# A change to a kernel

A Trainium2 kernel in raw Bass. Each change is traced through the code before it is run; then its result is given, and at the end why.

## The inputs

From the reference program:

~~~python
kernel_name = 'mk_gnn_ffn_d1_gnn_r8_648e0a'
~~~

The reference program's inputs, by name, type and shape:

~~~text
x: float32 [6250, 256]
src: int32 [106250]
dst: int32 [106250]
L0_gnn_Wq: float32 [256, 25]
L0_gnn_bq: float32 [25]
L0_gnn_Wk: float32 [256, 25]
L0_gnn_bk: float32 [25]
L0_ffn_gamma: float32 [256]
L0_ffn_beta: float32 [256]
L0_ffn_Wr: float32 [256, 8]
L0_ffn_br: float32 [8]
L0_ffn_W1: float32 [8, 256, 512]
L0_ffn_b1: float32 [8, 512]
L0_ffn_W2: float32 [8, 512, 256]
L0_ffn_b2: float32 [8, 256]
~~~

## The kernel

This version passes the check below. Parts that the changes do not touch are left out, as marked.

~~~python
import concourse.bass as bass
from concourse import mybir
from contextlib import ExitStack
F32 = mybir.dt.float32
BF16 = mybir.dt.bfloat16
F16 = mybir.dt.float16
I32 = mybir.dt.int32
I16 = mybir.dt.int16
U32 = mybir.dt.uint32
ALU = mybir.AluOpType
ACT = mybir.ActivationFunctionType
X_AXIS = mybir.AxisListType.X
XY_AXIS = mybir.AxisListType.XY
AT_LEAST = "sem-ge"
P = 128
N = 6250
D = 256
S = 25
E_IN = 106250
NE = 8
H = 512
EPS = 1e-5
NT = -(-N // P)
# ... lines 24 to 30 stand in the diff
HP = P // 2
HALF = NT * HP
HCH = CH * HP
BLK = P // 4
NBLK = HALF // BLK
NULL_H = NBLK
KEEP = LAST - HP
G = 4
GE = G * P
NG = -(-E_IN // GE)
# ... lines 41 to 44 left out
ROW = D + 1 + S
W1COLS = D + 1
XSLOTS = 4
PEEL = 2
ITEMS_AFTER = 4
ICOLS = 81
ITEMS = P * ICOLS
# ... lines 52 to 57 left out
MROW = D + 4
ECOLS = CAP // P
LCOLS = NE * ECOLS
FCOLS = 176
XN_BASE = NT * P
# ... lines 63 to 70 stand in the diff
    with ctx:
        def sb(name, shape, dt=F32):
            return ctx.enter_context(nc.sbuf_tensor(name, shape, dt))
        def sem(name):
            return ctx.enter_context(nc.semaphore(name))
# ... lines 76 to 79 left out
        xn_dram = nc.dram_tensor("xn_dram", (XN_ROWS, MROW), F32, kind="Internal").ap()
        acc = sb("acc", [P, NTX, ROW])
# ... lines 82 to 88 left out
        iota8 = sb("iota8", [P, NE])
        ecap = sb("ecap", [P, NE])
        tok = sb("tok", [P, NT])
        vmask = sb("vmask", [P, 1])
# ... lines 93 to 97 left out
        wrg = sb("wrg", [P, 2, NE])
        lbias = sb("lbias", [P, NE])
        gcol = sb("gcol", [P, 2])
        bcol = sb("bcol", [P, 2])
        epsc = sb("epsc", [P, 3])
        arena_b = sb("arena_b", [P, 9816])
# ... lines 104 to 108 left out
        probT = arena_b[:, 8448:9472].rearrange("p (b n) -> p b n", b=2)
        win_node = sb("win_node", [P, 2 * NTX])
        w1s = arena_b[:, 0:2048].rearrange("p (e c h) -> p e c h", e=2, c=2)
        w2s = arena_b[:, 2048:4096].rearrange("p (e c d) -> p e c d", e=2, c=4)
        b2b = arena_b[:, 4096:6144].rearrange("p (e d) -> p e d", e=NE)
        b1c = arena_b[:, 6144:6144 + 4 * NE]
        xrows = arena_b[:, 6400:6400 + 2 * MROW].rearrange("p (k r) -> p k r", k=2)
        xT = arena_b[:, 7000:7512].rearrange("p (c n) -> p c n", c=2)
# ... lines 117 to 123 stand in the diff
        dst16 = arena_a[:, 4500:4500 + 512].bitcast(I16)
        xlT = arena_a[:, 5100:5100 + 512].rearrange("p (b c n) -> p b c n", b=2, c=2)
        diag = arena_a[:, 5700:5700 + 4 * GP].bitcast(BF16).rearrange("p (k q) -> p k q", k=8)
# ... lines 127 to 131 left out
        first = arena_a[:, 10840:10840 + 2 * NG].rearrange("p (k g) -> p k g", k=2)
        stepw = arena_a[:, 11260:11260 + 2 * NG].rearrange("p (k g) -> p k g", k=2)
        gsel = arena_a[:, 11680:11680 + NG]
        g128 = arena_a[:, 11900:11900 + NG]
        zerog = arena_a[:, 12110:12110 + NG]
# ... lines 137 to 167 stand in the diff
        vals = sb("vals", [P, 4, 2])
        icode = arena_a[:, 7530:7530 + 2 * ICOLS].rearrange("p (x c) -> p x c", x=2)
        ivalid = arena_a[:, 7692:7692 + 2 * ICOLS].rearrange("p (x c) -> p x c", x=2)
        ilist = arena_a[0:ICOLS, 7856:7856 + P].bitcast(I16).rearrange("c (x p) -> c x p", x=2)
        n_max = sb("n_max", [1, 1])
        incl_i = sb("incl_i", [1, 2], I32)
# ... lines 174 to 176 left out
        qT = sb("qT", [P, 2, P])
        mask = sb("mask", [P, 2, GE], BF16)
# ... lines 179 to 202 stand in the diff
        zero8 = sb("zero8", [1, NE])
        eend_f = sb("eend_f", [1, NE])
        eend = sb("eend", [1, NE + 1], I32)
# ... lines 206 to 212 left out
        ps = ctx.enter_context(nc.psum_tensor("pb", [P, 8 * 512], F32))
        pb = [ps[:, i * 512:(i + 1) * 512] for i in range(8)]
# ... lines 215 to 226 left out
        s_it = sem("s_it")
        s_idx = [sem(f"s_idx{i}") for i in range(XSLOTS)]
        s_db = [sem(f"s_db{i}") for i in range(XSLOTS)]
        s_g = [sem(f"s_g{i}") for i in range(XSLOTS)]
        s_qs = sem("s_qs"); s_qt = sem("s_qt"); s_qTs = sem("s_qTs"); s_kts = sem("s_kts"); s_mask = sem("s_mask")
        s_sc = sem("s_sc"); s_om = sem("s_om"); s_nb = sem("s_nb")
# ... lines 233 to 239 stand in the diff
        a_st = sem("a_st"); a_mv = sem("a_mv"); a_ln = sem("a_ln"); a_rs = sem("a_rs")
        a_xn = sem("a_xn"); a_tp = sem("a_tp"); a_ev = sem("a_ev"); a_lg = sem("a_lg"); a_df = sem("a_df")
        a_ex = sem("a_ex"); a_as = sem("a_as"); a_pos = sem("a_pos"); a_slot = sem("a_slot")
        a_cnt = sem("a_cnt"); a_tail = sem("a_tail")
        b_w = [sem(f"b_w{i}") for i in range(2)]
        b_c = sem("b_c"); b_lf = sem("b_lf"); b_ln = sem("b_ln"); b_lz = sem("b_lz"); b_lx = sem("b_lx"); b_v = sem("b_v"); b_rl = sem("b_rl"); b_eq = sem("b_eq"); b_ws = sem("b_ws")
# ... lines 246 to 252 left out
        def kept(eng, value, low, high):
            return eng.snap(eng.to_reg(value), donate=True, min_val=low, max_val=high)
        def item_reader(eng, k):
# ... lines 256 to 265 left out
            def tiles(x, a):
                if ("t", x, a) not in known:
                    h = window(x, a)
                    known["t", x, a] = (kept(eng, (h + 1) >> 1, 0, NT), kept(eng, h >> 1, 0, NT))
                return known["t", x, a]
            def group(x, a):
# ... lines 272 to 278 stand in the diff
            else:
                at = bass.ds(c, 1)
            lo = eng.value_load(segl[0:1, at], min_val=0, max_val=ITEMS // 4 - 4)
            hi = eng.value_load(segh[0:1, at], min_val=1, max_val=ITEMS // 4 - 5)
            return lo, hi
        def counter(eng, k):
            known = {}
            def number(a, times=1):
# ... lines 287 to 302 left out
        def x_tiles(ap, lo, n):
            return ap[bass.ds(lo, n * HP), :].rearrange("(t p) d -> p t d", p=HP)
        halves = ((slice(0, HP), 0), (slice(HP, P), HALF))
        @block.sync
        def _(sp):
# ... lines 308 to 336 left out
            sp.wait_ge(s_m0, 1)
            sp.wait_ge(s_kb, NT)
# ... lines 339 to 347 stand in the diff
                number = counter(sp, k)
                _, _, group = item_reader(sp, k)
                for s in range(XSLOTS):
                    sp.wait_ge(s_mask, number(s + 1))
                    sp.sem_inc(tk_s, 1)
                    load_targets(sp, s, group, s + XSLOTS)
                    sp.wait_ge(s_g[s], sp.to_reg(k * (32 * G) + 32 * G))
                    sp.sem_inc(tk_s, 1)
                    load_sources(sp, s, group, s + XSLOTS)
# ... lines 357 to 390 left out
        def _(g):
# ... lines 392 to 427 left out
            g.iota(win2[:, 0, :].rearrange("p (a b) -> p a b", b=2), [[HP, NTX], [HP, 2]], base=0, channel_multiplier=1,
                   allow_small_or_imprecise_dtypes=True).then_inc(s_win, 1)
            g.iota(win2[:, 1, :].rearrange("p (a b) -> p a b", b=2), [[HP, NTX], [0, 2]], base=0, channel_multiplier=1,
# ... lines 431 to 439 stand in the diff
            g.wait_ge(s_edge, 64)
# ... lines 441 to 457 left out
            with g.Fori(0, n_quads) as k:
                number = counter(g, k)
                for j in range(XSLOTS):
                    s = (PEEL + j) % XSLOTS
                    g.wait_ge(s_idx[s], g.to_reg(k * 32 + (32 if j < XSLOTS - PEEL else 64)))
                    g.wait_ge(s_pv, number(PEEL + j + 1))
# ... lines 464 to 467 left out
            g.sem_inc(tk_g, 1)
            g.iota(lnone[:, :].rearrange("p (a b) -> p a b", b=2), [[0, FCOLS // 2], [P, 2]], base=XN_BASE + 1, channel_multiplier=1,
                   allow_small_or_imprecise_dtypes=True).then_inc(b_ln, 1)
            for k in range(2):
                g.dma_start(ybuf[:, k, :], W2[0:1, k * P:(k + 1) * P, :].rearrange("o p d -> p (o d)")).then_inc(b_sc[k], 16)
            def gather_block(listed, taken=None):
                if taken is not None:
                    g.wait_ge(b_xt, taken)
                    g.wait_ge(b_meta, taken)
                g.wait_ge(b_lx, listed)
                g.sem_inc(tk_g, 1)
                for k in range(2):
                    g.indirect_dma_start(
# ... lines 481 to 489 stand in the diff
                lo, hi = expert_ends(g, e)
                landed = g.to_reg(lo * 16 + 16)
# ... lines 492 to 506 left out
        def _(v):
# ... lines 508 to 518 left out
            v.memset(asg[:, :, :], 0.0).then_inc(s_v0, 1)
# ... lines 520 to 522 left out
            v.memset(kc[:, :], 0.0).then_inc(s_v0, 1)
# ... lines 524 to 530 stand in the diff
                    v.bn_stats(st[:, c % 2, u, :], acc[:, c * CH + u, 0:D]).then_inc(s_st, 1)
                v.wait_ge(s_st, CH * (c + 1))
                for u in range(CH):
                    v.bn_aggr(mv[:, c % 2, u, :], st[:, c % 2, u, :]).then_inc(s_mv, 1)
# ... lines 535 to 685 left out
            v.scalar_tensor_tensor(out=krow[:, :, :], in0=krow[:, :, :], scalar=-1.0 / DK, in1=acc[:, 0:NT, W1COLS:ROW],
                                   op0=ALU.mult, op1=ALU.mult).then_inc(s_eng0, 1)
# ... lines 688 to 690 left out
            v.tensor_reduce(nm_all[:, 0:NT], krow[:, :, :], axis=X_AXIS, op=ALU.add).then_inc(s_m0, 1)
# ... lines 692 to 710 stand in the diff
                v.tensor_copy(betas[:, h, :], bcol[:, h:h + 1].to_broadcast([P, P])).then_inc(a_wr, 1)
            v.wait_ge(a_lb, 1)
            v.tensor_tensor(lbias[:, :], pb[3][:, 0:NE], brb[:, :], ALU.add).then_inc(a_wr, 1)
# ... lines 714 to 762 left out
            def quad(k):
                number = counter(v, k)
                window, tiles, _ = item_reader(v, k)
                for j in range(4):
                    a = PEEL + j
# ... lines 768 to 869 stand in the diff
                            v.wait_ge(a_lm, c * PAIRS + i - 3)
# ... lines 871 to 886 stand in the diff
                v.wait_ge(s_acc, v.to_reg(hi * 4 + 3))
                v.sem_inc(tk_v, 1)
                finished(c)
# ... lines 890 to 896 stand in the diff
            n_items = kept(v, n_quads * 4 + PEEL, NG // 2, ITEMS)
            _, tiles, _ = item_reader(v, n_quads)
# ... lines 899 to 916 stand in the diff
            v.wait_ge(a_cnt, 2)
            v.tensor_scalar(nst_f[:, :], cnt_i[:, :], float(ST - 1), None, ALU.add).then_inc(b_v, 1)
# ... lines 919 to 979 left out
        def _(a):
# ... lines 981 to 992 left out
            for j in range(G):
# ... lines 994 to 1002 stand in the diff
                nc.scalar.activation(z, z, ACT.Exp, scale=2.0).then_inc(s_e2, 1)
            def inverse_0(c):
                z = qz[:, c * CH:(c + 1) * CH, :]
                a.wait_ge(s_e2, c + 1)
                nc.scalar.activation(z, z, ACT.Ln, bias=epsc[:, 2:3]).then_inc(s_ln2, 1)
# ... lines 1008 to 1086 left out
            def item(tiles, a_, number, landed):
                copy_q(a_ % XSLOTS, landed)
                copy_qT(number(a_ + 1))
                exponentials(a_ % 2, number(a_ + 1))
                copy_keys_of(tiles, a_ + 1)
                copy_probs(a_ % 2, number(a_ + 1))
            number = counter(a, 0)
# ... lines 1094 to 1096 left out
            def quad(k):
                number = counter(a, k)
                _, tiles, _ = item_reader(a, k)
# ... lines 1100 to 1159 stand in the diff
                for h in range(2):
                    nc.scalar.activation(xT[:, h, :], pb[0][:, h * ST:(h + 1) * ST], ACT.Identity,
                                         bias=bcol[:, h:h + 1], scale=gcol[:, h:h + 1]).then_inc(b_xe, 1)
# ... lines 1163 to 1165 left out
            with a.Fori(0, NE) as e:
                lo, hi = expert_ends(a, e)
# ... lines 1168 to 1181 left out
        def _(pe):
# ... lines 1183 to 1262 left out
            def sums(b, s, done, added):
                pe.wait_ge(s_pts, done)
                pe.wait_ge(s_acc, added)
                for j in range(G):
                    for x_ in range(2):
                        last = mm(sums_bank[b][HP * x_:HP * x_ + HP, 0:W1COLS],
# ... lines 1269 to 1277 stand in the diff
            pe.sem_inc(s_pv, XSLOTS)
            pe.wait_ge(s_m0, 1)
            pe.wait_ge(a_wr, 4)
            for h in range(2):
# ... lines 1282 to 1299 stand in the diff
            item(0, number, first=True)
# ... lines 1301 to 1353 stand in the diff
                    for h in range(2):
                        if k == 1 and h == 0 and taken is not None:
                            pe.wait_ge(b_ys, taken)
# ... lines 1357 to 1359 left out
            def expert(e, b, k):
                lo, hi = expert_ends(pe, e)
# ... lines 1362 to 1403 left out
~~~

## The check

Each version is built for the chip and then run in the instruction-level simulator with its race detector on. The run must end, and the outputs must be finite and agree with the reference within bounds. A version can fail by a data race, a semaphore race, a deadlock, NaN or inf, wrong values, a read of memory that it has not written, or a refusal by the build. The simulator fills memory that was never written with NaN and refuses most reads of bytes that still belong to an earlier tile.

## Change 1, to the kernel above

~~~diff
--- before.py
+++ after.py
@@ -24,7 +24,6 @@
 LAST = N - (NT - 1) * P
 CH = 7
 NCH = NT // CH
-CHROWS = CH * P
 NULL_T = NT
 NTX = NT + 1
 PAD_DST = NT * P - 1
@@ -63,8 +62,14 @@
 XN_ROWS = XN_BASE + ST
 FIRST_PART = 4
 MAXBLK = 2 * N // ST + NE
-CHBLK = 2 * CH
-PAIRS = 2 * CH
+FC = 8
+NF = NT // FC
+NSEG = NF + 1
+LAST_TILES = NT - NF * FC
+FROWS = FC * P
+FHCH = FC * HP
+CHBLK = 2 * FC
+PAIRS = 2 * FC
 OUT_ROWS = N + ST
 def build(nc, x, src, dst, Wq, bq, Wk, bk, gamma, beta, Wr, br, W1, b1, W2, b2, out):
     ctx = ExitStack()
@@ -117,7 +122,7 @@
         hT = arena_b[:, 7600:8624].rearrange("p (m n) -> p m n", m=4)
         ybuf = arena_b[:, 8700:9212].rearrange("p (k d) -> p k d", k=2)
         ysum = arena_b[:, 9300:9812].rearrange("p (k d) -> p k d", k=2)
-        arena_a = sb("arena_a", [P, 12712])
+        arena_a = sb("arena_a", [P, 13228])
         qz = arena_a[:, 0:NT * S].rearrange("p (t s) -> p t s", t=NT)
         rawf = arena_a[:, 1300:1300 + 1024]
         raw_i = arena_a[:, 2400:2400 + 2048].bitcast(I32).rearrange("p (k n) -> p k n", k=2)
@@ -137,31 +142,32 @@
         tail = arena_a[:, 7000:7000 + 2 * MROW].rearrange("p (k r) -> p k r", k=2)
         reach = arena_a[:, 8000:8000 + 2 * NG].rearrange("p (k g) -> p k g", k=2)
         itemidx = arena_a[:, 8500:8500 + ICOLS]
-        xr = arena_a[:, 9100:9100 + CH * D].rearrange("p (u d) -> p u d", u=CH)
-        rows = arena_a[:, 10892:10892 + CH * MROW].rearrange("p (u r) -> p u r", u=CH)
+        xr = arena_a[:, 9100:9100 + FC * D].rearrange("p (u d) -> p u d", u=FC)
+        rows = arena_a[:, 11148:11148 + FC * MROW].rearrange("p (u r) -> p u r", u=FC)
+        xr_last = sb("xr_last", [P, LAST_TILES, D])
         betas = arena_a[:, 12400:12400 + 2 * P].rearrange("p (h n) -> p h n", h=2)
-        xnT = sb("xnT", [P, 2, 2, P])
-        lbase = xnT[:, :, :, :].rearrange("p b c n -> p (b c n)")[:, 0:LCOLS]
+        xnT = arena_b[:, 7424:7424 + 4 * P].rearrange("p (b c n) -> p b c n", b=2, c=2)
+        lbase = arena_b[:, 7424:7424 + LCOLS]
         chthr = sb("chthr", [P, 1])
         chend = sb("chend", [P, 1])
         chi = sb("chi", [P, 1], I32)
         kc = sb("kc", [P, BLK])
-        segf = sb("segf", [1, NCH])
-        segl = sb("segl", [1, NCH], I32)
-        segh = sb("segh", [1, NCH], I32)
-        relcol = arena_b[:, 9704:9704 + CH + 1]
-        cbase = arena_b[:, 9714:9714 + NCH]
+        segf = sb("segf", [1, NSEG])
+        segl = sb("segl", [1, NSEG], I32)
+        segh = sb("segh", [1, NSEG], I32)
+        relcol = arena_b[:, 9704:9704 + FC + 1]
+        cbase = arena_b[:, 9714:9714 + NSEG]
         iota16 = arena_b[:, 9500:9500 + LCOLS // 2].bitcast(I16)
-        ab = sb("ab", [P, 4, P], F16)
-        bb = sb("bb", [P, 4, LCOLS], F16)
+        ab = arena_b[:, 7936:7936 + 2 * P].bitcast(F16).rearrange("p (i n) -> p i n", i=4)
+        bb = arena_b[:, 8448:8448 + 2 * LCOLS].bitcast(F16).rearrange("p (i n) -> p i n", i=4)
         ltok = sb("ltok", [P, LCOLS])
         lflatf = arena_a[:, 0:FCOLS]
         lnone = arena_a[:, FCOLS:2 * FCOLS]
         lflat = arena_a[:, 2 * FCOLS:3 * FCOLS].bitcast(I32)
-        st = sb("st", [P, 2, CH, 6])
-        mv = sb("mv", [P, 2, CH, 2])
-        lnv = sb("lnv", [P, 2, CH])
-        rstd = sb("rstd", [P, 2, CH])
+        st = sb("st", [P, 2, FC, 6])
+        mv = sb("mv", [P, 2, FC, 2])
+        lnv = sb("lnv", [P, 2, FC])
+        rstd = sb("rstd", [P, 2, FC])
         ghl = sb("ghl", [P, 2, 2], I32)
         ghb = sb("ghb", [P, 2, 2], I32)
         span = sb("span", [P, 2, 2], I32)
@@ -179,24 +185,24 @@
         nmo = sb("nmo", [P, 2])
         nbias = sb("nbias", [P, 2])
         alpha = sb("alpha", [P, 2])
-        rl = sb("rl", [P, CH])
-        lg = sb("lg", [P, CH, NE])
-        top = sb("top", [P, CH, NE])
-        topi = sb("topi", [P, CH, NE], U32)
-        idxf = sb("idxf", [P, CH, 2])
-        oh = sb("oh", [P, 2, CH, NE])
-        asg = sb("asg", [P, CH + 1, NE], BF16)
-        tdiff = sb("tdiff", [P, CH])
-        ex = sb("ex", [P, CH])
-        den2 = sb("den2", [P, CH])
-        w0 = sb("w0", [P, CH])
+        rl = sb("rl", [P, FC])
+        lg = sb("lg", [P, FC, NE])
+        top = sb("top", [P, FC, NE])
+        topi = sb("topi", [P, FC, NE], U32)
+        idxf = sb("idxf", [P, FC, 2])
+        oh = sb("oh", [P, 2, FC, NE])
+        asg = sb("asg", [P, FC + 1, NE], BF16)
+        tdiff = sb("tdiff", [P, FC])
+        ex = sb("ex", [P, FC])
+        den2 = sb("den2", [P, FC])
+        w0 = sb("w0", [P, FC])
         ebase = sb("ebase", [P, NE])
-        slotv = sb("slotv", [P, CH, NE])
-        slotp = sb("slotp", [P, 2, CH, NE])
-        slotf = sb("slotf", [P, 2, CH])
-        slots = sb("slots", [P, 2, CH], I32)
-        scol = sb("scol", [P, 2, CH])
-        spart = sb("spart", [P, 2, CH])
+        slotv = sb("slotv", [P, FC, NE])
+        slotp = sb("slotp", [P, 2, FC, NE])
+        slotf = sb("slotf", [P, 2, FC])
+        slots = sb("slots", [P, 2, FC], I32)
+        scol = sb("scol", [P, 2, FC])
+        spart = sb("spart", [P, 2, FC])
         cnt_i = sb("cnt_i", [1, NE], I32)
         nst_i = sb("nst_i", [1, NE], I32)
         nst_f = sb("nst_f", [1, NE])
@@ -233,7 +239,7 @@
         s_ms = sem("s_ms"); s_p = sem("s_p"); s_al = sem("s_al"); s_pt = sem("s_pt"); s_pts = sem("s_pts")
         s_pv = sem("s_pv"); s_acc = sem("s_acc")
         tk_v = sem("tk_v"); tk_a = sem("tk_a"); tk_p = sem("tk_p"); tk_g = sem("tk_g"); tk_s = sem("tk_s")
-        a_x = sem("a_x"); a_o = sem("a_o"); a_rw = sem("a_rw"); a_meta = sem("a_meta"); a_lgd = sem("a_lgd")
+        a_x = sem("a_x"); a_xl = sem("a_xl"); a_xz = sem("a_xz"); a_o = sem("a_o"); a_rw = sem("a_rw"); a_meta = sem("a_meta"); a_lgd = sem("a_lgd")
         a_ab = sem("a_ab"); a_lm = sem("a_lm"); a_ls = sem("a_ls"); a_lv = sem("a_lv")
         s_ch = sem("s_ch"); s_kc = sem("s_kc"); s_seg = sem("s_seg"); s_sg = sem("s_sg"); s_tk = sem("s_tk")
         a_v = sem("a_v"); a_wr = sem("a_wr"); a_lb = sem("a_lb"); a_x2 = sem("a_x2"); a_rl = sem("a_rl")
@@ -272,7 +278,7 @@
                 return kept(eng, (word(x, a) >> (16 * (a % 2) + 7)) & 255, 0, NG - 1)
             return window, tiles, group
         def quad_count(eng):
-            return eng.value_load(segh[0:1, NCH - 1:NCH], min_val=NG // 8, max_val=ITEMS // 4 - 4)
+            return eng.value_load(segh[0:1, NSEG - 1:NSEG], min_val=NG // 8, max_val=ITEMS // 4 - 4)
         def segment(eng, c):
             if isinstance(c, int):
                 at = slice(c, c + 1)
@@ -339,9 +345,11 @@
             sp.wait_ge(s_d16w, 16)
             for s in range(PEEL, XSLOTS):
                 load_targets(sp, s, group, s)
-            sp.dma_start(xr[0:HP, :, :], x_tiles(x, 0, CH)).then_inc(a_x, 16)
-            sp.dma_start(xr[HP:P, :, :], x_tiles(x, HALF, CH)).then_inc(a_x, 16)
-            sp.sem_inc(a_x, 32)
+            sp.wait_ge(a_xz, 1)
+            for rows_of, lo in halves:
+                sp.dma_start(xr[rows_of, :, :], x_tiles(x, lo, FC)).then_inc(a_x, 16)
+            sp.dma_start(xr_last[0:HP, :, :], x_tiles(x, NF * FHCH, LAST_TILES)).then_inc(a_xl, 16)
+            sp.dma_start(xr_last[HP:LAST, 0, :], x[N - KEEP:N, :]).then_inc(a_xl, 16)
             sp.sem_inc(a_rw, 16)
             sp.wait_ge(s_seg, 2)
             def quad(k):
@@ -431,9 +439,9 @@
                    allow_small_or_imprecise_dtypes=True).then_inc(s_win, 1)
             g.iota(iota16[:, :], [[1, LCOLS]], base=0, channel_multiplier=0,
                    allow_small_or_imprecise_dtypes=True).then_inc(s_tk, 1)
-            g.iota(relcol[:, 0:CH], [[P, CH]], base=1, channel_multiplier=1,
+            g.iota(relcol[:, 0:FC], [[P, FC]], base=1, channel_multiplier=1,
                    allow_small_or_imprecise_dtypes=True).then_inc(s_tk, 1)
-            g.iota(cbase[:, :], [[CHROWS, NCH]], base=0, channel_multiplier=0,
+            g.iota(cbase[:, :], [[FROWS, NSEG]], base=0, channel_multiplier=0,
                    allow_small_or_imprecise_dtypes=True).then_inc(s_tk, 1)
             g.iota(chthr[:, :], [[0, 1]], base=CHBLK, channel_multiplier=CHBLK,
                    allow_small_or_imprecise_dtypes=True).then_inc(s_tk, 1)
@@ -481,9 +489,9 @@
                         out=xrows[:, k, :], out_offset=None, in_=xn_dram[:, :],
                         in_offset=bass.IndirectOffsetOnAxis(ap=gidx[:, k:k + 1], axis=0)).then_inc(b_rl, 16)
             g.wait_ge(a_tail, 16 * (5 + NE))
-            g.wait_ge(a_rw, 16 + 16 * NCH)
+            g.wait_ge(a_rw, 16 + 16 * NSEG)
             gather_block(1)
-            g.wait_ge(a_o, 32 * NCH + 16)
+            g.wait_ge(a_o, 32 * NSEG)
             gather_block(2, 1)
             g.wait_ge(b_c, 1)
             def add_rows(e):
@@ -524,7 +532,9 @@
             v.memset(segl[:, :], 0).then_inc(s_v0, 1)
             v.memset(ltok[:, :], 0.0).then_inc(s_v0, 1)
             v.memset(kT[:, NT * P:NTX * P], 0.0).then_inc(s_v0, 1)
+            v.memset(xr_last[96:P, :, :], 0.0).then_inc(a_xz, 1)
             v.sem_inc(s_acc, 2)
+            v.sem_inc(a_ls, 1)
             def statistics_0(c):
                 v.wait_ge(s_x[c], 64 if c == NCH - 1 else 32)
                 for u in range(CH):
@@ -692,19 +702,19 @@
             v.wait_ge(s_m0, 1)
             v.wait_ge(s_kc, 1)
             v.wait_ge(s_v0, 16)
-            v.tensor_copy(segf[:, 0:NCH - 1], pb[7][0:1, 0:NCH - 1]).then_inc(s_sg, 1)
-            v.tensor_copy(segf[:, NCH - 1:NCH], incl_i[:, 0:1]).then_inc(s_sg, 1)
+            v.tensor_copy(segf[:, 0:NF], pb[7][0:1, 0:NF]).then_inc(s_sg, 1)
+            v.tensor_copy(segf[:, NF:NSEG], incl_i[:, 0:1]).then_inc(s_sg, 1)
             v.wait_ge(s_sg, 2)
             v.tensor_scalar(segf[:, 0:1], segf[:, 0:1], 2.0, None, ALU.max).then_inc(s_sg, 1)
-            for c in range(1, NCH):
+            for c in range(1, NSEG):
                 v.wait_ge(s_sg, 2 + c)
                 v.scalar_tensor_tensor(out=segf[:, c:c + 1], in0=segf[:, c - 1:c], scalar=3.0, in1=segf[:, c:c + 1],
                                        op0=ALU.add, op1=ALU.max).then_inc(s_sg, 1)
-            v.wait_ge(s_sg, 2 + NCH)
-            v.tensor_scalar(segl[:, 1:NCH], segf[:, 0:NCH - 1], 1.0, None, ALU.add).then_inc(s_seg, 1)
+            v.wait_ge(s_sg, 2 + NSEG)
+            v.tensor_scalar(segl[:, 1:NSEG], segf[:, 0:NF], 1.0, None, ALU.add).then_inc(s_seg, 1)
             v.tensor_copy(segh[:, :], segf[:, :]).then_inc(s_seg, 1)
             v.wait_ge(s_win, 8)
-            v.tensor_tensor(relcol[:, CH:CH + 1], relcol[:, CH - 1:CH], vmask[:, :], ALU.mult).then_inc(s_tk, 1)
+            v.tensor_tensor(relcol[:, FC:FC + 1], relcol[:, LAST_TILES - 1:LAST_TILES], vmask[:, :], ALU.mult).then_inc(s_tk, 1)
             v.tensor_copy(ebase[:, :], ecap[:, :]).then_inc(a_cnt, 1)
             for h in range(2):
                 v.tensor_scalar(wrg[:, h, :], wr[:, h, :], gcol[:, h:h + 1], None, ALU.mult).then_inc(a_wr, 1)
@@ -768,102 +778,121 @@
                     maximum(a % 2, tiles, a, number)
                     edge_mask((a + 1) % 2, (a + 1) % XSLOTS, window, a + 1, v.to_reg(k * 32 + 32 * ((a + 1) // XSLOTS + 1)))
                     add_sums((a - 1) % 2, tiles, a - 1, number(a + XSLOTS), number(a + 1))
+            def finishing_parts(last):
+                return (range(0, LAST_TILES),) if last else (range(0, FIRST_PART), range(FIRST_PART, FC))
             def finished(c, last=False):
-                t0 = c * CH
-                at = slice(t0, t0 + CH) if last else bass.ds(t0, CH)
-                v.reciprocal(rl[:, :], acc[:, at, D:W1COLS].rearrange("p u o -> p (u o)")).then_inc(a_rl, 1)
-                v.wait_ge(a_x, (c + 1) * 64)
+                t0 = c * FC
+                n = LAST_TILES if last else FC
+                x2 = xr_last if last else xr
+                at = slice(t0, t0 + n) if last else bass.ds(t0, n)
+                v.reciprocal(rl[:, 0:n], acc[:, at, D:W1COLS].rearrange("p u o -> p (u o)")).then_inc(a_rl, 1)
+                if last:
+                    v.wait_ge(a_xl, 32)
+                else:
+                    v.wait_ge(a_x, (c + 1) * 32)
                 v.wait_ge(a_rl, c + 1)
                 v.sem_inc(tk_v, 1)
-                parts = (range(0, FIRST_PART), range(FIRST_PART, CH))
-                for part in parts:
+                parts = finishing_parts(last)
+                def residual(part):
                     for u in part:
                         mine = acc[:, t0 + u, 0:D] if last else acc[:, bass.ds(t0 + u, 1), 0:D].rearrange("p o d -> p (o d)")
-                        v.scalar_tensor_tensor(out=xr[:, u, :], in0=mine, scalar=rl[:, u:u + 1], in1=xr[:, u, :],
+                        v.scalar_tensor_tensor(out=x2[:, u, :], in0=mine, scalar=rl[:, u:u + 1], in1=x2[:, u, :],
                                                op0=ALU.mult, op1=ALU.add).then_inc(a_x2, 1)
+                def statistics(part):
                     for u in part:
-                        v.wait_ge(a_x2, CH * c + u + 1)
-                        v.bn_stats(st[:, 0, u, :], xr[:, u, :]).then_inc(a_st, 1)
-                    v.wait_ge(a_st, CH * c + part[-1] + 1)
+                        v.wait_ge(a_x2, FC * c + u + 1)
+                        v.bn_stats(st[:, 0, u, :], x2[:, u, :]).then_inc(a_st, 1)
+                    v.wait_ge(a_st, FC * c + part[-1] + 1)
                     v.sem_inc(tk_v, 1)
                     for u in part:
                         v.bn_aggr(mv[:, 0, u, :], st[:, 0, u, :]).then_inc(a_mv, 1)
-                v.wait_ge(a_rw, (c + 1) * 16)
-                v.sem_inc(tk_v, 1)
-                for h, part in enumerate(parts):
+                def normalise(h, part):
                     v.wait_ge(a_rs, c * 2 + h + 1)
                     v.sem_inc(tk_v, 1)
                     for u in part:
-                        v.tensor_scalar(rows[:, u, 0:D], xr[:, u, :], mv[:, 0, u, 0:1], rstd[:, 0, u:u + 1],
+                        v.tensor_scalar(rows[:, u, 0:D], x2[:, u, :], mv[:, 0, u, 0:1], rstd[:, 0, u:u + 1],
                                         ALU.subtract, ALU.mult).then_inc(a_xn, 1)
-                v.wait_ge(a_lg, CH * (c + 1))
-                v.tensor_tensor(lg[:, :, :], pb[6][:, 0:CH * NE].rearrange("p (u e) -> p u e", u=CH),
-                                lbias[:, :].unsqueeze(1).to_broadcast([P, CH, NE]), ALU.add).then_inc(a_lgd, 1)
+                residual(parts[0])
+                statistics(parts[0])
+                if not last:
+                    residual(parts[1])
+                v.wait_ge(a_rw, (c + 1) * 16)
+                v.sem_inc(tk_v, 1)
+                normalise(0, parts[0])
+                if not last:
+                    statistics(parts[1])
+                    normalise(1, parts[1])
+                v.wait_ge(a_lg, FC * c + n)
+                v.tensor_tensor(lg[:, 0:n, :], pb[2][:, 0:n * NE].rearrange("p (u e) -> p u e", u=n),
+                                lbias[:, :].unsqueeze(1).to_broadcast([P, n, NE]), ALU.add).then_inc(a_lgd, 1)
             STEPS = 18
             def route(c, last=False):
-                n = [0]
+                n = LAST_TILES if last else FC
+                taken = [0]
                 def step(ins):
                     ins.then_inc(a_v, 1)
-                    n[0] += 1
+                    taken[0] += 1
                 def steps():
-                    return c * STEPS + n[0]
+                    return c * STEPS + taken[0]
                 v.wait_ge(a_lgd, c + 1)
                 v.sem_inc(tk_v, 1)
-                for u in range(CH):
+                for u in range(n):
                     ins = v.max(top[:, u, :], lg[:, u, :])
                 step(ins)
                 v.wait_ge(a_v, steps())
-                v.tensor_tensor(tdiff[:, :], top[:, :, 1], top[:, :, 0], ALU.subtract).then_inc(a_df, 1)
-                for u in range(CH):
+                v.tensor_tensor(tdiff[:, 0:n], top[:, 0:n, 1], top[:, 0:n, 0], ALU.subtract).then_inc(a_df, 1)
+                for u in range(n):
                     ins = v.max_index(topi[:, u, :], top[:, u, :], lg[:, u, :])
                 step(ins)
                 v.wait_ge(a_v, steps())
-                step(v.tensor_copy(idxf[:, :, :], topi[:, :, 0:2]))
+                step(v.tensor_copy(idxf[:, 0:n, :], topi[:, 0:n, 0:2]))
                 v.wait_ge(a_v, steps())
                 for r in range(2):
-                    step(v.tensor_tensor(oh[:, r, :, :], iota8[:, :].unsqueeze(1).to_broadcast([P, CH, NE]),
-                                         idxf[:, :, r:r + 1].to_broadcast([P, CH, NE]), ALU.is_equal))
+                    step(v.tensor_tensor(oh[:, r, 0:n, :], iota8[:, :].unsqueeze(1).to_broadcast([P, n, NE]),
+                                         idxf[:, 0:n, r:r + 1].to_broadcast([P, n, NE]), ALU.is_equal))
                 v.wait_ge(a_v, steps())
-                ins = v.tensor_tensor(asg[:, 0:CH, :], oh[:, 0, :, :], oh[:, 1, :, :], ALU.add)
+                ins = v.tensor_tensor(asg[:, 0:n, :], oh[:, 0, 0:n, :], oh[:, 1, 0:n, :], ALU.add)
                 if last:
                     step(ins)
                     v.wait_ge(a_v, steps())
-                    ins = v.tensor_scalar(asg[:, CH - 1, :], asg[:, CH - 1, :], vmask[:, :], None, ALU.mult)
+                    step(v.memset(asg[:, n:n + 1, :], 0.0))
+                    v.wait_ge(a_v, steps())
+                    ins = v.tensor_scalar(asg[:, n - 1, :], asg[:, n - 1, :], vmask[:, :], None, ALU.mult)
                 ins.then_inc(a_as, 1)
-                step(v.tensor_copy(rows[:, :, D], tok[:, c * CH:(c + 1) * CH] if last else tok[:, bass.ds(c * CH, CH)]))
-                step(v.tensor_copy(rows[:, :, D + 3], idxf[:, :, 0]))
+                step(v.tensor_copy(rows[:, 0:n, D], tok[:, c * FC:c * FC + n] if last else tok[:, bass.ds(c * FC, n)]))
+                step(v.tensor_copy(rows[:, 0:n, D + 3], idxf[:, 0:n, 0]))
                 v.wait_ge(a_ex, c + 1)
-                step(v.tensor_scalar(den2[:, :], ex[:, :], 1.0, None, ALU.add))
+                step(v.tensor_scalar(den2[:, 0:n], ex[:, 0:n], 1.0, None, ALU.add))
                 v.wait_ge(a_v, steps())
-                step(v.reciprocal(w0[:, :], den2[:, :]))
+                step(v.reciprocal(w0[:, 0:n], den2[:, 0:n]))
                 v.wait_ge(a_v, steps())
-                step(v.tensor_tensor(rows[:, :, D + 1], ex[:, :], w0[:, :], ALU.mult))
+                step(v.tensor_tensor(rows[:, 0:n, D + 1], ex[:, 0:n], w0[:, 0:n], ALU.mult))
                 v.wait_ge(a_v, steps())
-                v.tensor_tensor(rows[:, :, D + 2], w0[:, :], rows[:, :, D + 1], ALU.subtract).then_inc(a_meta, 1)
-                ahead = pb[7][:, 0:(CH + 1) * NE].rearrange("p (u e) -> p u e", u=CH + 1)
+                v.tensor_tensor(rows[:, 0:n, D + 2], w0[:, 0:n], rows[:, 0:n, D + 1], ALU.subtract).then_inc(a_meta, 1)
+                ahead = pb[7][:, 0:(n + 1) * NE].rearrange("p (u e) -> p u e", u=n + 1)
                 v.wait_ge(a_pos, c + 1)
-                step(v.tensor_tensor(slotv[:, :, :], ahead[:, 0:CH, :],
-                                     ebase[:, :].unsqueeze(1).to_broadcast([P, CH, NE]), ALU.add))
+                step(v.tensor_tensor(slotv[:, 0:n, :], ahead[:, 0:n, :],
+                                     ebase[:, :].unsqueeze(1).to_broadcast([P, n, NE]), ALU.add))
                 v.wait_ge(a_v, steps())
-                step(v.tensor_tensor(ebase[:, :], ebase[:, :], ahead[:, CH, :], ALU.add))
+                step(v.tensor_tensor(ebase[:, :], ebase[:, :], ahead[:, n, :], ALU.add))
                 for r in range(2):
-                    step(v.tensor_tensor(slotp[:, r, :, :], oh[:, r, :, :], slotv[:, :, :], ALU.mult))
+                    step(v.tensor_tensor(slotp[:, r, 0:n, :], oh[:, r, 0:n, :], slotv[:, 0:n, :], ALU.mult))
                 v.wait_ge(a_v, steps())
-                step(v.tensor_reduce(slotf[:, :, :], slotp[:, :, :, :], axis=X_AXIS, op=ALU.add))
+                step(v.tensor_reduce(slotf[:, :, 0:n], slotp[:, :, 0:n, :], axis=X_AXIS, op=ALU.add))
                 v.wait_ge(a_v, steps())
-                step(v.tensor_copy(slots[:, :, :], slotf[:, :, :]))
+                step(v.tensor_copy(slots[:, :, 0:n], slotf[:, :, 0:n]))
                 v.wait_ge(a_v, steps())
-                step(v.tensor_scalar(slots[:, :, :], slots[:, :, :], 7, None, ALU.arith_shift_right))
+                step(v.tensor_scalar(slots[:, :, 0:n], slots[:, :, 0:n], 7, None, ALU.arith_shift_right))
                 v.wait_ge(a_v, steps())
-                step(v.tensor_copy(scol[:, :, :], slots[:, :, :]))
+                step(v.tensor_copy(scol[:, :, 0:n], slots[:, :, 0:n]))
                 v.wait_ge(a_v, steps())
-                v.scalar_tensor_tensor(out=spart[:, :, :], in0=scol[:, :, :], scalar=-float(P), in1=slotf[:, :, :],
+                v.scalar_tensor_tensor(out=spart[:, :, 0:n], in0=scol[:, :, 0:n], scalar=-float(P), in1=slotf[:, :, 0:n],
                                        op0=ALU.mult, op1=ALU.add).then_inc(a_slot, 1)
-                assert n[0] == STEPS + last, n[0]
+                assert taken[0] == STEPS + 2 * last, taken[0]
                 v.wait_ge(a_slot, c + 1)
                 v.sem_inc(tk_v, 1)
-                for u in range(CH):
-                    row_col = relcol[:, CH:CH + 1] if last and u == CH - 1 else relcol[:, u:u + 1]
+                for u in range(n):
+                    row_col = relcol[:, FC:FC + 1] if last and u == n - 1 else relcol[:, u:u + 1]
                     for r in range(2):
                         i = 2 * u + r
                         if i >= 4:
@@ -871,16 +900,16 @@
                             v.sem_inc(tk_v, 1)
                         v.tensor_scalar(ab[:, i % 4, :], iota16[:, 0:P], spart[:, r, u:u + 1], row_col, ALU.is_equal, ALU.mult)
                         v.tensor_scalar(bb[:, i % 4, :], iota16[:, :], scol[:, r, u:u + 1], None, ALU.is_equal).then_inc(a_ab, 1)
-                v.wait_ge(a_lm, (c + 1) * PAIRS)
+                v.wait_ge(a_lm, c * PAIRS + 2 * n)
                 v.sem_inc(tk_v, 1)
                 at = slice(c, c + 1) if last else bass.ds(c, 1)
-                v.tensor_scalar(lbase[:, :], pb[6][:, 0:LCOLS], 0.0, cbase[:, at], ALU.is_gt, ALU.mult).then_inc(a_lv, 1)
-                v.tensor_tensor(ltok[:, :], ltok[:, :], pb[6][:, 0:LCOLS], ALU.add).then_inc(a_lv, 1)
+                v.tensor_scalar(lbase[:, :], pb[2][:, 0:LCOLS], 0.0, cbase[:, at], ALU.is_gt, ALU.mult).then_inc(a_lv, 1)
+                v.tensor_tensor(ltok[:, :], ltok[:, :], pb[2][:, 0:LCOLS], ALU.add).then_inc(a_lv, 1)
                 v.wait_ge(a_lv, c * 2 + 2)
                 v.sem_inc(tk_v, 1)
                 v.tensor_tensor(ltok[:, :], ltok[:, :], lbase[:, :], ALU.add).then_inc(a_ls, 1)
             v.wait_ge(s_seg, 2)
-            with v.Fori(0, NCH - 1) as c:
+            with v.Fori(0, NF) as c:
                 lo, hi = segment(v, c)
                 with v.Fori(lo, hi) as k:
                     quad(k)
@@ -890,7 +919,7 @@
                 with v.Fori(hi, hi + 1) as k:
                     quad(k)
                 route(c)
-            lo, hi = segment(v, NCH - 1)
+            lo, hi = segment(v, NF)
             with v.Fori(lo, hi) as k:
                 quad(k)
             n_quads = quad_count(v)
@@ -899,18 +928,18 @@
             add_sums(1, tiles, 1, v.to_reg(n_items + XSLOTS), v.to_reg(n_items + 1))
             v.wait_ge(s_acc, n_items + 2)
             v.sem_inc(tk_v, 1)
-            finished(NCH - 1, last=True)
-            route(NCH - 1, last=True)
+            finished(NF, last=True)
+            route(NF, last=True)
             def rows_of_block(i):
                 v.tensor_copy(gidx[:, :], lflat[:, bass.ds(i * 2, 2)]).then_inc(b_lx, 1)
-            v.wait_ge(a_ls, NCH)
+            v.wait_ge(a_ls, 1 + NSEG)
             v.wait_ge(b_ln, 1)
             v.scalar_tensor_tensor(out=lflatf[:, 0:2], in0=ltok[:, 0:2], scalar=0.0, in1=lnone[:, 0:2],
                                    op0=ALU.is_equal, op1=ALU.mult).then_inc(b_lz, 1)
             v.wait_ge(b_lz, 1)
             v.scalar_tensor_tensor(out=gidx[:, :], in0=lflatf[:, 0:2], scalar=-1.0, in1=ltok[:, 0:2],
                                    op0=ALU.add, op1=ALU.add).then_inc(b_lx, 1)
-            v.wait_ge(a_slot, NCH)
+            v.wait_ge(a_slot, NSEG)
             v.tensor_tensor(nst_f[:, :], ebase[0:1, :], ecap[0:1, :], ALU.subtract).then_inc(b_v, 1)
             v.wait_ge(b_v, 1)
             v.tensor_copy(cnt_i[:, :], nst_f[:, :]).then_inc(a_cnt, 1)
@@ -994,9 +1023,9 @@
                 a.dma_start(bkcol[j * BAND:j * BAND + S, :], bk.rearrange("(s o) -> s o", o=1)).then_inc(s_wl, 16)
             def inverse_std(c):
                 a.wait_ge(s_mv, CH * (c + 1))
-                nc.scalar.activation(lnv[:, c % 2, :], mv[:, c % 2, :, 1], ACT.Ln, bias=epsc[:, 0:1]).then_inc(s_ln, 1)
+                nc.scalar.activation(lnv[:, c % 2, 0:CH], mv[:, c % 2, 0:CH, 1], ACT.Ln, bias=epsc[:, 0:1]).then_inc(s_ln, 1)
                 a.wait_ge(s_ln, c + 1)
-                nc.scalar.activation(rstd[:, c % 2, :], lnv[:, c % 2, :], ACT.Exp, scale=-0.5).then_inc(s_rs, 1)
+                nc.scalar.activation(rstd[:, c % 2, 0:CH], lnv[:, c % 2, 0:CH], ACT.Exp, scale=-0.5).then_inc(s_rs, 1)
             def exp_0(c):
                 z = qz[:, c * CH:(c + 1) * CH, :]
                 a.wait_ge(s_qks, c + 1)
@@ -1100,60 +1129,58 @@
                 for j in range(4):
                     item(tiles, PEEL + j, number, a.to_reg(k * (32 * G) + 32 * G * ((PEEL + j) // XSLOTS + 1)))
             def load_x(c):
-                lo = kept(a, c * HCH, 0, (NCH - 1) * HCH)
-                rest = kept(a, c * HCH + (HALF + (CH - 1) * HP + KEEP) - ((c + 2) >> 3) * (HP - KEEP), 0, N - HP + KEEP)
-                a.dma_start(xr[0:HP, :, :], x_tiles(x, lo, CH)).then_inc(a_x, 16)
-                a.dma_start(xr[HP:P, 0:CH - 1, :], x_tiles(x, lo + HALF, CH - 1)).then_inc(a_x, 16)
-                a.dma_start(xr[HP:LAST, CH - 1, :], x[bass.ds(lo + (HALF + (CH - 1) * HP), KEEP), :]).then_inc(a_x, 16)
-                a.dma_start(xr[LAST:P, CH - 1, :], x[bass.ds(rest, HP - KEEP), :]).then_inc(a_x, 16)
+                lo = kept(a, c * FHCH, 0, (NF - 1) * FHCH)
+                for rows_of, half in halves:
+                    a.dma_start(xr[rows_of, :, :], x_tiles(x, lo + half, FC)).then_inc(a_x, 16)
             def store_x2(c):
-                a.wait_ge(a_x2, CH * (c + 1))
-                a.dma_start(x_tiles(out, c * HCH, CH), xr[0:HP, :, :]).then_inc(a_o, 16)
-                if not isinstance(c, int):
-                    a.dma_start(x_tiles(out, c * HCH + HALF, CH), xr[HP:P, :, :]).then_inc(a_o, 16)
-                else:
-                    a.dma_start(x_tiles(out, c * HCH + HALF, CH - 1), xr[HP:P, 0:CH - 1, :]).then_inc(a_o, 16)
-                    a.dma_start(out[N - KEEP:N, :], xr[HP:LAST, CH - 1, :]).then_inc(a_o, 16)
-            def store_normal(c):
+                a.wait_ge(a_x2, FC * (c + 1))
+                for rows_of, half in halves:
+                    a.dma_start(x_tiles(out, c * FHCH + half, FC), xr[rows_of, :, :]).then_inc(a_o, 16)
+            def store_last_x2():
+                a.wait_ge(a_x2, FC * NF + LAST_TILES)
+                a.dma_start(x_tiles(out, NF * FHCH, LAST_TILES), xr_last[0:HP, :, :]).then_inc(a_o, 16)
+                a.dma_start(out[N - KEEP:N, :], xr_last[HP:LAST, 0, :]).then_inc(a_o, 16)
+            def store_normal(c, n=FC):
                 a.wait_ge(a_meta, c + 1)
-                a.dma_start(xn_dram[bass.ds(c * CHROWS, CHROWS), :].rearrange("(u p) d -> p u d", p=P), rows[:, :, :]).then_inc(a_rw, 16)
-            def finished(c):
-                for h, (lo_, hi_) in enumerate(((0, FIRST_PART), (FIRST_PART, CH))):
-                    a.wait_ge(a_mv, CH * c + hi_)
+                a.dma_start(xn_dram[bass.ds(c * FROWS, n * P), :].rearrange("(u p) d -> p u d", p=P), rows[:, 0:n, :]).then_inc(a_rw, 16)
+            def finished(c, parts=((0, FIRST_PART), (FIRST_PART, FC))):
+                for h, (lo_, hi_) in enumerate(parts):
+                    a.wait_ge(a_mv, FC * c + hi_)
                     nc.scalar.activation(lnv[:, 0, lo_:hi_], mv[:, 0, lo_:hi_, 1], ACT.Ln, bias=epsc[:, 1:2], scale=1.0 + EPS)\
                         .then_inc(a_ln, 1)
                     a.wait_ge(a_ln, c * 2 + h + 1)
                     nc.scalar.activation(rstd[:, 0, lo_:hi_], lnv[:, 0, lo_:hi_], ACT.Exp, scale=-0.5).then_inc(a_rs, 1)
-                for u in range(CH):
-                    a.wait_ge(a_tp, c * CH + u + 1)
-                    nc.scalar.copy(xnT[:, u % 2, :, :].rearrange("p c n -> p (c n)"), pb[4 + u % 2][:, 0:D]).then_inc(a_ev, 1)
-                store_x2(c)
-            def route(c):
+                    for u in range(lo_, hi_):
+                        a.wait_ge(a_tp, c * FC + u + 1)
+                        nc.scalar.copy(xnT[:, u % 2, :, :].rearrange("p c n -> p (c n)"), pb[4 + u % 2][:, 0:D]).then_inc(a_ev, 1)
+            def route(c, n=FC):
                 a.wait_ge(a_df, c + 1)
-                nc.scalar.activation(ex[:, :], tdiff[:, :], ACT.Exp).then_inc(a_ex, 1)
-                store_normal(c)
+                nc.scalar.activation(ex[:, 0:n], tdiff[:, 0:n], ACT.Exp).then_inc(a_ex, 1)
+                store_normal(c, n)
             def next_rows(c):
-                a.wait_ge(a_xn, CH * (c + 1))
+                a.wait_ge(a_xn, FC * (c + 1))
                 a.wait_ge(a_o, 32 * (c + 1))
-                load_x(c + 1)
+                load_x(kept(a, c + 1 - ((c + (9 - NF)) >> 3), 0, NF - 1))
             a.wait_ge(s_seg, 2)
-            with a.Fori(0, NCH - 1) as c:
+            with a.Fori(0, NF) as c:
                 lo, hi = segment(a, c)
                 with a.Fori(lo, hi) as k:
                     quad(k)
                 finished(c)
+                store_x2(c)
                 with a.Fori(hi, hi + 1) as k:
                     quad(k)
                 next_rows(c)
                 route(c)
-            lo, hi = segment(a, NCH - 1)
+            lo, hi = segment(a, NF)
             with a.Fori(lo, hi) as k:
                 quad(k)
             n_items = kept(a, quad_count(a) * 4 + PEEL, NG // 2, ITEMS)
             a.wait_ge(s_acc, n_items + 2)
             a.sem_inc(tk_a, 1)
-            finished(NCH - 1)
-            route(NCH - 1)
+            finished(NF, ((0, LAST_TILES),))
+            store_last_x2()
+            route(NF, LAST_TILES)
             a.preload_act_table_set("gelu_and_others")
             def xT_copy(ready):
                 a.wait_ge(b_xt, ready)
@@ -1269,9 +1296,12 @@
                                   probT[:, b, j * P + HP * x_:j * P + HP * x_ + HP],
                                   xg[:, (s * 2 + x_) * G + j, 0:W1COLS], start=j == 0, stop=j == G - 1)
                 last.then_inc(s_pv, 1)
-            def item(a, number, first=False):
+            def item(a, number, first=False, listed=None):
                 q_transposes(number(a + 1))
                 scores(number(a + 1))
+                if listed is not None:
+                    pe.wait_ge(a_ls, listed)
+                    pe.sem_inc(tk_p, 1)
                 if not first:
                     sums((a - 1) % 2, (a - 1) % XSLOTS, number(a), number(a))
                 prob_transposes(a % 2, number(a + 1))
@@ -1282,18 +1312,19 @@
                 last = mm(pb[3][:, 0:NE], betas[:, h, :], wr[:, h, :], start=h == 0, stop=h == 1)
             last.then_inc(a_lb, 1)
             number = counter(pe, 0)
-            def quad(k, fresh=False):
+            def quad(k, listed=None):
                 number = counter(pe, k)
                 for j in range(4):
-                    item(PEEL + j, number, first=fresh and j == 0)
+                    item(PEEL + j, number, first=listed is not None and j == 0, listed=listed if j == 0 else None)
             def last_sums(a, number):
                 sums(a % 2, a % XSLOTS, number(a + 1), number(a + 1))
-            def fresh_quad(lo):
+            def fresh_quad(lo, c):
+                listed = pe.to_reg(c + 1)
                 with pe.Fori(lo, lo + 1) as k:
-                    quad(k, fresh=True)
+                    quad(k, listed)
             def segment_quads(c):
                 lo, hi = segment(pe, c)
-                fresh_quad(lo)
+                fresh_quad(lo, c)
                 with pe.Fori(lo + 1, hi) as k:
                     quad(k)
                 return hi
@@ -1301,53 +1332,51 @@
             item(1, number)
             last_sums(1, number)
             def transposes_a(c, u):
-                pe.wait_ge(a_xn, c * CH + u + 1)
+                pe.wait_ge(a_xn, c * FC + u + 1)
                 for h in range(2):
                     last = nc.tensor.transpose(pb[4 + u % 2][:, h * P:(h + 1) * P], rows[:, u, h * P:(h + 1) * P], ident[:, :])
                 last.then_inc(a_tp, 1)
             def logits(c, u):
-                pe.wait_ge(a_ev, c * CH + u + 1)
+                pe.wait_ge(a_ev, c * FC + u + 1)
                 for h in range(2):
-                    last = mm(pb[6][:, u * NE:(u + 1) * NE], xnT[:, u % 2, h, :], wrg[:, h, :],
+                    last = mm(pb[2][:, u * NE:(u + 1) * NE], xnT[:, u % 2, h, :], wrg[:, h, :],
                               start=h == 0, stop=h == 1, skip_group_check=True)
                 last.then_inc(a_lg, 1)
-            def finished(c):
+            def finished(c, n=FC):
                 transposes_a(c, 0)
-                for u in range(1, CH):
+                for u in range(1, n):
                     transposes_a(c, u)
                     logits(c, u - 1)
-                logits(c, CH - 1)
+                logits(c, n - 1)
                 pe.wait_ge(a_lgd, c + 1)
                 pe.sem_inc(tk_p, 1)
-            def route(c):
-                flat = asg[:, :, :].rearrange("p u e -> p (u e)")
-                width = (CH + 1) * NE
+            def route(c, n=FC):
+                flat = asg[:, 0:n + 1, :].rearrange("p u e -> p (u e)")
+                width = (n + 1) * NE
                 pe.wait_ge(a_as, c + 1)
                 mm(pb[7][:, 0:width], tri[:, :], flat, start=True, stop=False, skip_group_check=True)
-                for d in range(1, CH + 1):
+                for d in range(1, n + 1):
                     last = mm(pb[7][:, d * NE:width], ones_b[:, :], flat[:, 0:width - d * NE],
-                              start=False, stop=d == CH, skip_group_check=True)
+                              start=False, stop=d == n, skip_group_check=True)
                 last.then_inc(a_pos, 1)
-                for i in range(PAIRS):
+                for i in range(2 * n):
                     pe.wait_ge(a_ab, c * PAIRS + i + 1)
-                    mm(pb[6][:, 0:LCOLS], ab[:, i % 4, :], bb[:, i % 4, :], start=i == 0, stop=i == PAIRS - 1).then_inc(a_lm, 1)
-                pe.wait_ge(a_ls, c + 1)
-                pe.sem_inc(tk_p, 1)
+                    mm(pb[2][:, 0:LCOLS], ab[:, i % 4, :], bb[:, i % 4, :], start=i == 0, stop=i == 2 * n - 1).then_inc(a_lm, 1)
             pe.wait_ge(s_seg, 2)
-            with pe.Fori(0, NCH - 1) as c:
+            with pe.Fori(0, NF) as c:
                 hi = segment_quads(c)
                 last_sums(PEEL + 3, counter(pe, pe.snap(hi - 1)))
                 finished(c)
-                fresh_quad(hi)
+                fresh_quad(hi, c)
                 last_sums(PEEL + 3, counter(pe, hi))
                 route(c)
-            segment_quads(NCH - 1)
+            segment_quads(NF)
             n_items = kept(pe, quad_count(pe) * 4 + PEEL, NG // 2, ITEMS)
             sums(1, 1, pe.to_reg(n_items), pe.to_reg(n_items))
             pe.wait_ge(s_acc, n_items + 2)
             pe.sem_inc(tk_p, 1)
-            finished(NCH - 1)
-            route(NCH - 1)
+            finished(NF, LAST_TILES)
+            route(NF, LAST_TILES)
             def x_transposes(loaded, taken=None):
                 pe.wait_ge(b_rl, loaded)
                 for k in range(2):
~~~

### Trace

1. The diff, hunk by hunk.
 - Constants: FC=8, NF=6, NSEG=7, LAST_TILES=1, FROWS=1024, FHCH=512, CHBLK=PAIRS=16.
 - `arena_a` grows to 13228. `xr` and `rows` become eight tiles, and `xr_last` is new.
 - `xnT`, `lbase`, `ab` and `bb` move into `arena_b`. `segf`, `segl`, `segh`, `relcol`, `cbase` and the statistics tiles are resized.
 - The routing tiles go to FC. New semaphores are `a_xl` and `a_xz`.
 - `quad_count` uses NSEG. SP loads eight tiles plus the last one.
 - GpSimd: the iotas and the `a_rw` and `a_o` totals change.
 - Vector: `xr_last` memset, an early `a_ls` increment, segment arithmetic, reordered `finished`, `route` with n, and `pb[2]` for `pb[6]`.
 - Scalar: sliced Ln/Exp, new loads and stores, and copies moved inside the parts.
 - PE: the `a_ls` wait moves into the first item, `pb[2]` is used, and loops run over n.

2. Segments. NT=49 and six chunks of 8 give 48 tiles, so one remains. LAST=106 and KEEP=42. `segf[:, 0:NF]` takes six values and column 6 takes the quad count, so all seven are written. `segl[:, 1:NSEG]` has six outputs from `segf[:, 0:NF]`, and column 0 comes from the memset. The thresholds 16..96 stay below NBLK=98. The shapes agree.

3. Layout of `arena_a`. `xr` is 9100..11148, and `rows` is 11148..11148+2080=13228, exactly the arena's end. `betas` at 12400..12656 lies under `rows`. Can `rows` be written before PE reads `betas`? Vector waits `a_lb`, which follows that matmul, before the loop that writes `rows`. Closed. The SBUF balance is about 2 KiB for the arena and 1 KiB for `xr_last`, plus small tiles, against the removed `xnT` (2 KiB), `ab` (1 KiB) and `bb`. Growth is small.

4. `xr_last`. Are partitions 106..127 written? The memset covers 96..127. SP waits `a_xz` 1, then loads 0..63 and 64..105. Vector waits `a_xl` 32, the full count of both DMAs. Every partition has bytes, and the overlap at 96..105 is ordered.

5. x loads. `a_x` gets 32 from SP, and Vector waits 32(c+1). After chunk 0, Scalar waits `a_xn` 8 and `a_o` 32, then loads index 1-((0+3)>>3)=1. For c=2 it loads 3. For c=5 it loads 6-(8>>3)=5, a harmless reload within bounds. `a_o` ends at 6*32+32=224=32*NSEG. `a_rw` starts at 16 and ends at 16+112, matching the wait.

6. Statistics order. Could the split deadlock? Vector does residual and statistics of tiles 0..3, residual 4..7, then normalises 0..3 after `a_rs`. Scalar needs `a_mv` 4 for that, and it is already given. Scalar then copies four transposes fed by `a_xn` 1..4. Vector takes statistics 4..7 without waiting on those copies, so no cycle forms. Last: `a_ln` 13, `a_rs` 13, `a_mv` 49 and `a_lg` 49 all match.

7. Last `route`. n=1: two extra steps (memset of `asg` column 1, the plain add) give 18+2, as asserted. `relcol` columns 0..7 come from the iota. Column 8 is column 0 times `vmask`, and u=0 uses it. It occupies 9704..9713, below `cbase` at 9714. Values reach 1024, exact in fp16. PE waits `a_ab` 96+1 and 96+2, and Vector waits `a_lm` 96+2.

8. `a_ls` handshake. It starts at 1, and after c routes it is 1+c. `fresh_quad(lo, c)` waits c+1, so segment 1 waits 2, given by route 0. The final wait is 1+7=8. PE reaches this wait after `q_transposes` and `scores`. Do those touch `pb[2]`, which Vector may still read? Their banks are in omitted lines, so this stays open. The `pb[7]` readers finish before `a_slot` and hence before the `a_ab` increments that PE has waited for.

9. `bb` over `probT`. `bb` is 8448..8448+2*LCOLS, and `probT` is 8448..9472. Vector writes `bb` only after `a_pos`, which PE raises after `last_sums`. The Trainium skill's tensor engine page says matmuls start and complete in program order, so the `probT` reads are over. Scalar's next `copy_probs` follows PE's prob transposes, which come after the `a_ls` wait and hence after every `bb` read. Closed inside the loop.

10. `xnT` at 7424..7936. Scalar rewrites it for tile u+2 only after transpose u+2, and PE issues that after logits u. Its `xT` overlap (7000..7512) belongs to the FFN, reached through `b_xt` after the final `a_ls`. Closed.

11. `bb` against the other names in `arena_b`. `ybuf = arena_b[:, 8700:9212]`. GpSimd issues, after its own quad loop and `tk_g`, `g.dma_start(ybuf[:, k, :], W2[...]).then_inc(b_sc[k], 16)`, before `gather_block` and so before its printed waits for `a_tail` and `a_rw`. In the earlier code this range met only `probT` among the printed names, free once attention ends; `bb` was a separate tensor. LCOLS is in part omitted: `iota16` from 9500 must end by 9704, so LCOLS is at most 408. All tokens may choose one expert, so full per-expert room is at least 49 columns and LCOLS at least 392. With 392, `bb` slot 0 is 8448..8644 and slot 1 is 8644..8840.

12. Can the last route meet that DMA? It has n=1, so i=0 and i=1 are used. Slot 1 overlaps `ybuf` k=0 (8700..8956) at 8700..8840. Vector writes `bb[:, 1, :]` and PE reads it during route(6), after `s_acc` has reached n_items+2. GpSimd's writes to `lnone` and `ybuf` need attention to be over; nothing printed makes them follow `a_lm` or `a_ls`. Nor does Vector wait `b_sc` in the printed route. The omitted wait just before `tk_g` is unseen, and no changed line adds one for route(6). The printed lines leave DMA write and Vector write/PE read unordered.

13. Weighing. Counts and shapes hold, and `probT` is guarded by `a_ls`. The `pb[2]` question is unresolved. The strongest finding is the `ybuf` fill landing on `bb` slot 1 while the last segment's listing uses it. The forecast is that the race detector reports this overlap in `arena_b`; the risk to this forecast is the omitted GpSimd wait.

Verdict before the run: it fails with a data race (chance of passing: 35 in 100).

### Result

The version failed with a data race.

~~~text
RaceCondition: Single-core race (core 0)
WRITE(arena_b) without proper synchronization with prior op WRITE(arena_b) that updates b_sc0 to 16, but this WRITE only waited on b_sc0 >= 0. The prior op is SDMA packets on SWDGE queue 0 (qPoolDynamic) engines 0,1,2,3,4,5,6,7,8,9,10,11,12,13,14,15 (#949 on engine 0).
Prior Instruction I-854 :  PL DMACopy out=[dt.float32@arena_b_set+8700:[[9816, 128], [1, 256]]] in=[dt.float32@in_L0_ffn_W2_dram_set:[[256, 128], [1, 256]]] queue=qPoolDynamic mode=Copy oob_is_err=True cce_op=AluOpType.bypass single_packet=False ant_dge_precooked=False  update:S[b_sc0]+=16
Current Instruction I-3962 : DVE TensorScalarPtr out=[dt.float16@arena_b_set+17304:[[19632, 128], [1, 408]]] in=[dt.int16@arena_b_set+19000:[[19632, 128], [1, 408]], dt.float32@scol_set+8:[[16, 128], [1, 1]]] op0=AluOpType.is_equal reverse0=False op1=AluOpType.bypass reverse1=False apply_transpose=False is_tensor_scalar_addr=False is_scalar_tensor_tensor=False is_tensor_tensor_scan=False negate_second_output=False  update:S[a_ab]++1
~~~

## Trying a fix

Steps 11 and 12 found it: I-854 fills `ybuf` at 8700..8956; I-3962 writes `bb` slot 1, fp16 17304, words 8652..8856 with LCOLS 408. The fill must follow the final `a_ls`, 1 + NSEG; a GpSimd wait supplies that order and keeps the new layout.

~~~diff
--- before.py
+++ after.py
@@ -477,4 +477,6 @@
             g.iota(lnone[:, :].rearrange("p (a b) -> p a b", b=2), [[0, FCOLS // 2], [P, 2]], base=XN_BASE + 1, channel_multiplier=1,
                    allow_small_or_imprecise_dtypes=True).then_inc(b_ln, 1)
+            g.wait_ge(a_ls, 1 + NSEG)
+            g.sem_inc(tk_g, 1)
             for k in range(2):
                 g.dma_start(ybuf[:, k, :], W2[0:1, k * P:(k + 1) * P, :].rearrange("o p d -> p (o d)")).then_inc(b_sc[k], 16)
~~~

Vector raises `a_ls` to 8 only after `a_lm` 98, so the `bb` writes and PE's reads precede both fills. No cycle forms: `lnone` is issued before the wait, and the last route needs nothing printed from GpSimd after it. The remaining risks are a fault later in the experts' phase, such as an omitted use of `arena_a` under the idle reload of `xr`, and an omitted reader of `tk_g`. Passing is likely. Chance of passing: 82 in 100.

The patched version passed the check.

The run confirms that the `a_ls` wait cures the fault; the patched version was not run on a chip. Both fills now follow the last listing. The fill with k=1, 8956..9212, needed no such wait against `route(6)`, whose slots end at 8856. Little further order is added, as `gather_block(1)` already waits `b_lx`, raised after the final `a_ls`.

## Why change 1 failed

Steps 11 and 12 had the cause right. The deciding rule comes from the race message and from the Trainium skill's DMA page: a DMA's data has landed only at the full completion count, so a wait for that count orders a later write to its bytes, as does issuing the DMA itself after the last use. Before the change `bb` was its own `sb("bb", ...)` tensor, which protected it. A chip could be harmed: W2 bytes landing late would replace the one-hot columns that PE multiplies (not run).

The trace in hindsight. The forecast was right. Step 3's "Growth is small" is false: the removed `xnT`, `ab` and `bb` (4*408 fp16, about 3.2 KiB) take more than the arena's growth, `xr_last` and the small tiles add, so SBUF use falls. In step 1, `segf`, `segl`, `segh` and `cbase` keep their size, since NCH and NSEG are both 7; for the same reason the `a_rw` total, which step 1 says changes, stays 128. Step 12's `8700..8840` rested on a supposed 392 columns; with 408, the overlap ends at 8856. Step 11's bound "at most 408" is exactly the real value. The omitted wait before `tk_g` was left open; the message shows that nothing there ordered the pair. Step 8's `pb[2]` doubt rested on left-out banks; the patched version keeps `pb[2]`, so the check raises nothing there, which settles nothing about the chip.

To carry over. When a separate tensor moves into a shared arena, compare its byte range with every other name in that arena, small priming DMAs included. For each overlap with a DMA's destination, find the order: a wait on the DMA's completion count before the first write under the new name, where the DMA's bytes are no longer needed, or a wait that holds the DMA until the last use.
